# A change to a kernel

A Trainium2 kernel in raw Bass. Each change is traced through the code before it is run; then its result is given, and at the end why.

## The inputs

From the reference program:

~~~python
kernel_name = 'mk_vit_tower_d1_tok_img768_r4_bb1511'
~~~

The reference program's inputs, by name, type and shape:

~~~text
x: float32 [16, 3, 96, 96]
L0_tok_ln1_w: float32 [768]
L0_tok_ln1_b: float32 [768]
L0_tok_W: float32 [768, 192]
L0_tok_b: float32 [192]
L0_tok_ln2_w: float32 [192]
L0_tok_ln2_b: float32 [192]
L0_tok_cls: float32 [1, 192]
L0_tok_pos: float32 [37, 192]
L0_attn_gamma: float32 [192]
L0_attn_W_in: float32 [384, 192]
L0_attn_b_in: float32 [384]
L0_attn_conv_w: float32 [384, 4]
L0_attn_A: float32 [384, 16]
L0_attn_Bp: float32 [384, 16]
L0_attn_C: float32 [384, 16]
L0_attn_W_out: float32 [192, 384]
L0_attn_b_out: float32 [192]
L0_ffn_moe0_W1: float32 [192, 768]
L0_ffn_moe0_b1: float32 [768]
L0_ffn_moe0_W2: float32 [768, 192]
L0_ffn_moe0_b2: float32 [192]
L0_ffn_A1_W: float32 [5, 192, 768]
L0_ffn_A1_b: float32 [5, 768]
L0_ffn_A2_W: float32 [5, 768, 192]
L0_ffn_A2_b: float32 [5, 192]
L0_ffn_G_W: float32 [6, 192, 2]
L0_ffn_mids: int32 [64]
~~~

## The kernel

This version passes the check below. Parts that the changes do not touch are left out, as marked.

~~~python
import math
import concourse.bass as bass
from concourse import mybir
from contextlib import ExitStack
def vit_tower_kernel(nc, x, ln1_w, ln1_b, tok_W, tok_b, ln2_w, ln2_b, cls, pos,
                     gamma, W_in, b_in, conv_w, A, Bp, C, W_out, b_out,
                     m0_W1, m0_b1, m0_W2, m0_b2, A1_W, A1_b, A2_W, A2_b, G_W, out):
    F32 = mybir.dt.float32
    ALU = mybir.AluOpType
    ACT = mybir.ActivationFunctionType
    AX = mybir.AxisListType
    MUL, ADD, SUB = ALU.mult, ALU.add, ALU.subtract
    NB, NC, IMG, _ = x.shape
    P = 16
    NH = NW = IMG // P
    BH = NB * NH
    D = tok_W.shape[1]
    DL, DR = 128, D - 128
    S = NH * NW
    T = S + 1
    NS = NB * S
    E = W_in.shape[0]
# ... lines 23 to 25 left out
    NCLS = 6
    CT = NCLS * NB
    NPT = T - NCLS
    HID = m0_W1.shape[1]
    M = HID // 128
    NEXP = A1_W.shape[0]
    NLO, NHI = 3, 2
# ... lines 33 to 35 left out
    HH = HID // 2
    M2 = M // 2
    EPS5, EPS6 = 1e-5, 1e-6
    NBG = [3, 2, 3, 2, 3, 3]
    B0 = [0, 14, 3, 6, 8, 11]
    NG = len(NBG)
    ROWS = [n * S for n in NBG]
    CLS = 3 * S
    FULL = [CLS + 1] + ROWS[1:]
    FC = 6 * S + 1
    RW = 96
    XC = NS - 2 * S + RW + 2
    EO = [0, 2, 1]
# ... lines 49 to 53 left out
    QR = QB * NPT
# ... lines 55 to 60 stand in the diff
            return ctx.enter_context(nc.sbuf_tensor(name, shape, F32))
# ... lines 62 to 71 left out
        def sem(name):
            return ctx.enter_context(nc.semaphore(name))
        ident = sb("ident", [128, 128])
        ones = sb("ones", [1, 128])
# ... lines 76 to 82 stand in the diff
        vf = sb("vf", [128, S])
        tb_v = sb("tb_v", [128, 2, S])
# ... lines 85 to 95 stand in the diff
        hid_lo = within(pixel_area, M * NB * NPT, [CT, HID])
        hid_hi = within(pixel_area, M * NB * NPT + HID, [128, HID])
# ... lines 98 to 108 left out
        xr = within(line_area, 0, [BH, KC, NW, 128])
# ... lines 110 to 117 stand in the diff
        A2bc = sb("A2bc", [CT, D])
# ... lines 119 to 126 left out
        o_par = within(powr_area, M * 128 + M * CT, [128, D])
# ... lines 128 to 134 stand in the diff
        w0 = sb("w0", [128, 3])
# ... lines 136 to 138 left out
        ob = sb("ob", [CLS + 1, D])
# ... lines 140 to 142 left out
        m0b2_bc = sb("m0b2_bc", [128, D])
# ... lines 144 to 150 stand in the diff
        rs2 = sb("rs2", [128, NG])
# ... lines 152 to 158 left out
        xs = sb("xs", [CLS + 1, NG, D + DR])
# ... lines 160 to 166 stand in the diff
        dT = sb("dT", [128, 2, 2, FC])
        st4 = sb("st4", [CLS + 1, NG, 6])
# ... lines 169 to 175 stand in the diff
        perm = sb("perm", [128, NCLS // 2, NB, 2])
        A1_sb = sb("A1_sb", [128, NEXP, HID])
        A1R = sb("A1R", [128, NEXP, HH])
        A1b_lo = sb("A1b_lo", [CT, HID])
        A1b_hi = sb("A1b_hi", [128, HID])
# ... lines 181 to 187 stand in the diff
        lg = sb("lg", [CT, 2])
# ... lines 189 to 195 left out
        h3, x4 = h, xs
        o = within(xT_area, 24 * CLS, [QR, NQ, D])
        oc1, oc = xs[0:CT, 0, 0:D], xs[0:CT, 1, 0:D]
        ps = ctx.enter_context(nc.psum_tensor("ps", [128, 8, 512], F32))
        h_dram = nc.dram_tensor("h_scratch", [NB, T, D], F32).ap()
        l_ln1, l_gam, l_bin, l_ssm, l_cw, l_tokb, l_cls, l_ln2, l_pos, l_vec, l_bout, l_b2 = [sem(f"l_{n}") for n in (
# ... lines 202 to 204 left out
        l_Win, l_Wout, l_G, l_A1, l_A1b, l_A2, l_A2b, l_W1, l_W2 = [sem(f"l_{n}") for n in (
# ... lines 206 to 208 left out
        pool_step, ident_ready, const_ready, table_ready, posb_ready, perm_ready, co_ready, K_ready = [sem(n) for n in (
            "pool_step", "ident_ready", "const_ready", "table_ready", "posb_ready", "perm_ready", "co_ready",
# ... lines 211 to 218 stand in the diff
            "h_free", "h2_ready", "rc_ready", "xs_ready", "Y_ready", "u_ready", "h3_ready", "x4_ready")]
        xc_ready, gmax_ready, oc_ready, o_ready, plo_ready, phi_ready = [sem(n) for n in (
# ... lines 221 to 223 left out
        rs2_ready, rs3_ready, r_ready, KT_ready, Kh_ready, bK_ready, dT_ready, w0_ready, ob_ready, Psb_ready = [
            sem(n) for n in ("rs2_ready", "rs3_ready", "r_ready", "KT_ready", "Kh_ready", "bK_ready", "dT_ready",
                             "w0_ready", "ob_ready", "Psb_ready")]
        vcol_ready, x4T_cls, x4T_half, x4T_ready, hid_ready, hlo_ready, hhi_ready, hpar_ready, hcls_ready, gexp_ready, opar_ready = [
            sem(n) for n in (
# ... lines 229 to 241 stand in the diff
            return slice(S * B0[g], XC) if g == 1 else cols(g)
        def ycols(g):
            c0 = 2 * ROWS[g - 1] if g % 2 else 0
            return slice(c0, c0 + 2 * ROWS[g])
        PTILES = [[(0, 0, PT)], [(0, PT, PT), (0, 2 * PT, PT)],
# ... lines 247 to 250 left out
        def xbank(g):
            b = 1 + 2 * (g % 2)
            return ps[:, b:b + 2, :].rearrange("p k (s c) -> p (k s) c", s=2)[:, 0:3]
# ... lines 254 to 261 left out
        def _(sp):
# ... lines 263 to 278 left out
            load_x(2, 1)
# ... lines 280 to 286 stand in the diff
            sp.dma_start(tokb[RW + 1:RW + 2, :], tok_b.unsqueeze(0)).then_inc(l_tokb, 16)
            sp.dma_start(ln2w_bc[:, :], ln2_w.partition_broadcast(CLS)).then_inc(l_ln2, 16)
            sp.dma_start(ln2b_bc[:, :], ln2_b.partition_broadcast(CLS)).then_inc(l_ln2, 16)
# ... lines 290 to 311 stand in the diff
            def save_h3(g):
                sp.wait_ge(h3_ready, g + 1)
# ... lines 314 to 344 left out
        def _(pool):
            g_ = nc.gpsimd
            n_step = [0]
            def step(ins):
                n_step[0] += 1
                ins.then_inc(pool_step, 1)
                return n_step[0]
# ... lines 352 to 360 left out
            pool.wait_ge(pool_step, k2)
            g_.affine_select(out=blk[:, :], in_=blk[:, :], compare_op=ALU.is_ge, fill=0.0,
# ... lines 363 to 369 stand in the diff
            g_.memset(eps5[:, :], EPS5).then_inc(const_ready, 1)
            pool.wait_ge(pool_step, k)
# ... lines 372 to 374 left out
            for j in range(2):
# ... lines 376 to 381 stand in the diff
                g_.tensor_scalar(xr[:, i].rearrange("p n (y w) -> p n y w", y=HB),
# ... lines 383 to 429 left out
            def residual_scales(g):
                n = FULL[g]
                pool.wait_ge(rc_ready, g + 1)
                k = step(g_.tensor_scalar(nm3[0:n, g:g + 1], ag3[0:n, g, 0:1], -1.0, 1.0, MUL, MUL))
                g_.tensor_scalar(one3[0:n, g:g + 1], s3[0:n, g, 0:1], 1.0, 1.0, MUL, ADD).then_inc(co_ready, 1)
                pool.wait_ge(pool_step, k)
                g_.tensor_tensor(nm3[0:n, g:g + 1], nm3[0:n, g:g + 1], s3[0:n, g, 0:1], MUL).then_inc(co_ready, 1)
            def add_ob(g):
                n = FULL[g]
                pool.wait_ge(r_ready, g + 1)
                if g == 0:
                    pool.wait_ge(ob_ready, 1)
                    pool.wait_ge(l_bout, 16)
                    k = step(g_.tensor_tensor(ob[:, :], ob[:, :], bout_bc[:, :], ADD))
                    pool.wait_ge(pool_step, k)
                g_.tensor_tensor(r[0:n, g, :], r[0:n, g, :], ob[0:n, :], ADD).then_inc(rob_ready, 1)
# ... lines 446 to 459 stand in the diff
                k = step(g_.tensor_tensor(u1[:, :, 1:3], Kk[:, :, 2:0:-1],
# ... lines 461 to 463 left out
                g_.tensor_tensor(u_rep[:, :, 0:CLS].rearrange("p e (b t) -> p e b t", b=3),
# ... lines 465 to 486 stand in the diff
                g_.tensor_scalar(xcR[:, 0:3, B0[g]:b1], x4TT[:, 1, B0[g]:b1, 0:NCLS]
# ... lines 488 to 493 left out
        def _(act):
            a_ = nc.scalar
            def copy(dst, src, **kw):
                return a_.activation(dst, src, ACT.Identity, **kw)
# ... lines 498 to 534 left out
            act.wait_ge(l_gam, 48)
# ... lines 536 to 542 stand in the diff
            act.dma_start(bin_col[:, :], b_in.rearrange("(p e) -> p e", e=ET)).then_inc(l_bin, 16)
            def roots2(g):
                act.wait_ge(var2, g + 1)
                a_.activation(rs2[0:ROWS[g], g:g + 1], ve2[0:ROWS[g], g:g + 1], ACT.Sqrt).then_inc(rs2_ready, 1)
            def roots3(g):
                n = FULL[g]
                act.wait_ge(var3, g + 1)
                a_.activation(s3[0:n, g, 0:1], ag3[0:n, g, 1:2], ACT.Sqrt, bias=eps5[0:n, :]).then_inc(rs3_ready, 1)
                a_.activation(s3[0:n, g, 1:2], ag3[0:n, g, 1:2], ACT.Sqrt).then_inc(rs3_ready, 1)
            def put_r(g):
                n = FULL[g]
                act.wait_ge(co_ready, 2 * (g + 1))
                copy(r[0:n, g, :], h2[0:n, g, :], bias=nm3[0:n, g:g + 1], scale=one3[0:n, g:g + 1]
                     ).then_inc(r_ready, 1)
            def put_dT(g):
# ... lines 558 to 578 stand in the diff
                    act.wait_ge(t_O, g - g % 2 if g < 4 else g - 1)
                nt, rows = len(PTILES[g]), PTILES[g][0][2]
                copy(Psb[g % 2][0:rows, 0:nt], ps[0:rows, 5 + g % 2, 0:nt * D].rearrange("p (s d) -> p s d", s=nt)
                     ).then_inc(Psb_ready, 1)
            roots2(0)
# ... lines 584 to 602 stand in the diff
            K2b = K2.rearrange("p e s (b f) -> p e s b f", f=S)
# ... lines 604 to 640 stand in the diff
                if g == 0:
                    copy(x4TT[:, :, :, 0], src[:, :, CLS:CLS + 1].broadcast_to([128, 2, NB])).then_inc(x4T_cls, 1)
                for s in range(2):
                    ins = copy(x4TT[:, s, B0[g]:B0[g] + NBG[g], 1:T],
                               src[:, s, 0:ROWS[g]].rearrange("p (b t) -> p b t", t=S))
# ... lines 646 to 672 stand in the diff
            a_.activation(hid_hi, hid_hi, ACT.Gelu).then_inc(hhi_ready, 1)
            act.wait_ge(pads_ready, 4)
            for q in range(2):
                act.wait_ge(t_tlo, q + 1)
                copy(hid_par[:, M2 * q:M2 * (q + 1), :, 0:CT // 2],
                     ps[:, 6 + q, 0:M2 * CT].rearrange("p (m c j) -> p m j c", m=M2, j=2)).then_inc(hpar_ready, 1)
# ... lines 679 to 685 stand in the diff
            act.wait_ge(t_dnpar, 1)
            copy(o_par[:, :], ps[:, 6, 0:D]).then_inc(opar_ready, 1)
        @block.vector
        def _(dve):
            v = nc.vector
            n_step = [0]
            def step(ins):
                n_step[0] += 1
                ins.then_inc(vec_step, 1)
                return n_step[0]
            v.memset(rs2[96:128, 0:1], 1.0).then_inc(pads_ready, 1)
            v.memset(tokb[RW:RW + 2, :], 0.0).then_inc(cols_ready, 1)
            v.memset(xT[:, :, NS:], 0.0).then_inc(cols_ready, 1)
# ... lines 699 to 705 stand in the diff
# ... lines 706 to 757 left out
# ... lines 758 to 771 stand in the diff
# ... lines 772 to 774 left out
            def center(g):
                n = ROWS[g]
                dve.wait_ge(t_h, 2 * (g // 2) + 2)
                k = step(v.bn_stats(st2[0:n, g, :], hbank(g)[:, 0:D]))
                dve.wait_ge(vec_step, k)
# ... lines 780 to 785 stand in the diff
                                       SUB, MUL).then_inc(h_free, 1)
            def tokens(g):
# ... lines 788 to 795 left out
# ... lines 796 to 801 stand in the diff
                v.bn_aggr(ag3[0:n, g, :], st3[0:n, g, :]).then_inc(var3, 1)
            def normed(g):
# ... lines 804 to 812 left out
                if g < 2:
                    v.tensor_scalar(xs[0:n, g, D:], h2[0:n, g, DL:], ag3[0:n, g, 0:1], s3[0:n, g, 1:2], SUB, MUL
                                    ).then_inc(xd_ready, 1)
# ... lines 816 to 822 stand in the diff
                    v.tensor_scalar(w0[:, :], xbank(0)[:, :, FC - 1], 1.0, None, MUL).then_inc(w0_ready, 1)
# ... lines 824 to 841 left out
            def norm4(g):
                n = FULL[g]
                dve.wait_ge(t_O, g + 1)
                dve.wait_ge(rob_ready, g + 1)
                v.tensor_tensor(h3[0:n, g, :], oslot(g), r[0:n, g, :], ADD).then_inc(h3_ready, 1)
                dve.wait_ge(h3_ready, g + 1)
                k = step(v.bn_stats(st4[0:n, g, :], h3[0:n, g, :]))
                dve.wait_ge(vec_step, k)
                k = step(v.bn_aggr(ag4[0:n, g, :], st4[0:n, g, :]))
                dve.wait_ge(vec_step, k)
                v.tensor_scalar(ve4[0:n, g:g + 1], ag4[0:n, g, 1:2], EPS5, None, ADD).then_inc(var4, 1)
            def apply4(g):
                n = FULL[g]
                dve.wait_ge(rs4_ready, g + 1)
                dve.wait_ge(t_d, g + 1)
                v.tensor_scalar(x4[0:n, g, 0:D], h3[0:n, g, :], ag4[0:n, g, 0:1], rs4[0:n, g:g + 1], SUB, MUL
                                ).then_inc(x4_ready, 1)
# ... lines 859 to 894 stand in the diff
            for g in range(NG):
# ... lines 896 to 907 left out
            def finish(q):
                dve.wait_ge(t_dn, q + 1)
# ... lines 910 to 922 stand in the diff
# ... lines 923 to 956 left out
        def _(pe):
            t = nc.tensor
            def mm(out_, lhsT, rhs, start, stop):
                return t.matmul(out_, lhsT, rhs, start=start, stop=stop, skip_group_check=True)
# ... lines 961 to 996 left out
            def turn_Win_rest():
                pe.wait_ge(wT_ready, 1)
                for e in range(ET):
                    ins = t.transpose(ps[:, 6, e * 128:(e + 1) * 128], Win_sb[:, e, DL:], ident[:, :])
# ... lines 1001 to 1008 stand in the diff
# ... lines 1009 to 1023 left out
            for nw in range(NW):
                out_ = ps[0:3, nw // 3, 0:3 * BH].rearrange("p (q n) -> p n q", n=3)[:, nw % 3]
# ... lines 1026 to 1030 left out
            turn_Win_rest()
# ... lines 1032 to 1038 stand in the diff
            fold([2, 3])
            pe.wait_ge(l_Wout, 32)
            pe.wait_ge(wT_ready, 2)
# ... lines 1042 to 1056 stand in the diff
            def transform(g):
                n = ROWS[g]
                pe.wait_ge(xs_ready, g + 1)
                pe.wait_ge(*((xd_ready, g + 1) if g < 2 else (xda_ready, g - 1)))
                if g == 0:
                    pe.wait_ge(xT_ready, 6)
                elif g == 1:
                    pe.wait_ge(wT_ready, 4)
                    pe.wait_ge(vcol_ready, 1)
                else:
                    pe.wait_ge(dT_ready, g if g > 2 else 1)
                R, w = FULL[g], 2 * n + (1 if g == 0 else 0)
# ... lines 1069 to 1077 stand in the diff
                if g == 1:
# ... lines 1079 to 1091 stand in the diff
                    pe.wait_ge(Psb_ready, g - 1)
# ... lines 1093 to 1101 left out
            def invert(g):
# ... lines 1103 to 1111 left out
                R, RA = FULL[g], 2 * CLS - PT
# ... lines 1113 to 1115 left out
                elif g % 2 == 0:
# ... lines 1117 to 1128 stand in the diff
                    pe.wait_ge(x4T_ready, g)
# ... lines 1130 to 1141 left out
            for i, e in enumerate(EO):
# ... lines 1143 to 1170 stand in the diff
            turn_x4(1)
            invert(3)
            project_out(5)
            turn_x4(2)
# ... lines 1175 to 1200 stand in the diff
                ins.then_inc(t_dn, 1)
# ... lines 1202 to 1212 stand in the diff
            pe.wait_ge(l_G, 32)
            pe.wait_ge(xc_ready, NG)
            pe.wait_ge(h3_ready, NG)
# ... lines 1216 to 1256 stand in the diff
            pe.wait_ge(l_A2, 16 * NEXP)
# ... lines 1258 to 1296 left out
~~~

## The check

Each version is built for the chip and then run in the instruction-level simulator with its race detector on. The run must end, and the outputs must be finite and agree with the reference within bounds. A version can fail by a data race, a semaphore race, a deadlock, NaN or inf, wrong values, a read of memory that it has not written, or a refusal by the build. The simulator fills memory that was never written with NaN and refuses most reads of bytes that still belong to an earlier tile. The race detector takes semaphore waits and drains, with what follows from them, as order. Queue order serves between TensorE's matmuls and transposes, except in the row-tile case below; on another engine it does not order a compute instruction's write after an earlier compute instruction's read, whatever the distance. It also counts as data races, when nothing orders them, two engines on one PSUM bank and 32-partition quadrant, reads included; two matmuls from different row tiles of one tiling mode into one bank and quadrant; and two Pool instructions in which different Q7 cores both read or both write the same 16 partitions, the cores being counted from each operand's start partition. A wait on an engine's compute instruction covers its earlier compute instructions. Most reads of SBUF or PSUM bytes last written under another tensor's name are refused, padding included.

## Change 1, to the kernel above

~~~diff
--- before.py
+++ after.py
@@ -55,6 +55,7 @@
     UPB = [(0, 8), (8, 8)]
     PT = 120
     WARM, WARM2 = 7, 2
+    KP = 72
     ctx = ExitStack()
     with ctx:
         def sb(name, shape):
@@ -76,7 +77,7 @@
         table_row = sb("table_row", [1, 2])
         eps5 = sb("eps5", [128, 1])
         neg_half = sb("neg_half", [128, 1])
-        Fk = sb("Fk", [T, 2 * S + T])
+        Fk = sb("Fk", [KP, 2 * S + T])
         pt = sb("pt", [128, 3])
         blk = sb("blk", [128, 3])
         tcol = sb("tcol", [128, 1])
@@ -85,11 +86,12 @@
         tb_n = sb("tb_n", [128, 2, S])
         tb_s = sb("tb_s", [128, 2, S])
         F = sb("F", [128, FC])
-        F2 = sb("F2", [2 * S, 4 * S])
-        GW = 3 * CLS + 1 + 2 * S + 1
+        Fz = sb("Fz", [2 * S, 2 * CLS - PT + 4 * S])
+        F2 = Fz[:, 2 * CLS - PT:]
+        GW = 3 * CLS + 2 + 4 * S
         G = sb("G", [PT, GW])
         gC1, gA1, gA0 = G[:, 0:CLS], G[:, CLS:2 * CLS + 1], G[:, 2 * CLS + 1:3 * CLS + 2]
-        gB1, gB2 = G[:, CLS:CLS + 2 * S], G[:, 3 * CLS + 2:]
+        gB2, gB1 = G[:, 3 * CLS + 2:3 * CLS + 2 + 2 * S], G[:, 3 * CLS + 2 + 2 * S:GW]
         pixel_area = sb("pixel_area", [128, NC * P * IMG])
         x_sb = within(pixel_area, 0, [BH, NC, P * IMG])
         hid = within(pixel_area, 0, [128, M, NB * NPT])
@@ -110,8 +112,8 @@
         A2_sb = within(line_area, 0, [128, NEXP, M, D])
         ln1_col = sb("ln1_col", [128, 2, H2, NC])
         tokb = sb("tokb", [RW + 2, D])
-        fold_rows = sb("fold_rows", [3, D + 1])
-        vrow = sb("vrow", [M, 128])
+        fold_rows = sb("fold_rows", [KP, D + 1])
+        vrow = sb("vrow", [KP, 128])
         b1_col = sb("b1_col", [128, M])
         bin_col = sb("bin_col", [128, ET])
         gcol = sb("gcol", [128, 2])
@@ -128,7 +130,7 @@
         Gk = sb("Gk", [128, T, ET])
         Kk = sb("Kk", [128, T, ET])
         ktmp = sb("ktmp", [128, DC, T, ET])
-        KT = sb("KT", [T, E])
+        KT = sb("KT", [KP, E])
         kr = sb("kr", [128, 3, S])
         K2 = sb("K2", [128, 3, 2, CLS])
         bK = sb("bK", [128, 3, T])
@@ -144,7 +146,7 @@
         st1 = sb("st1", [BH, NW, NC, 6])
         ag1 = sb("ag1", [BH, NW, 2])
         ms1 = sb("ms1", [BH, NW, 3])
-        ms1T = sb("ms1T", [3, NS])
+        ms1T = sb("ms1T", [KP, NS])
         st2 = sb("st2", [CLS, NG, 6])
         ag2 = sb("ag2", [CLS, NG, 2])
         ve2 = sb("ve2", [CLS, NG])
@@ -160,7 +162,7 @@
         r = sb("r", [CLS + 1, NG, D])
         Win_sb = sb("Win_sb", [128, ET, D + DR])
         WoutL = sb("WoutL", [128, E])
-        WoutR = sb("WoutR", [DR, E])
+        WoutR = sb("WoutR", [128, E])
         WinT = sb("WinT", [128, E])
         WinR = sb("WinR", [128, E])
         WoutT = sb("WoutT", [128, ET, D])
@@ -169,7 +171,6 @@
         ag4 = sb("ag4", [CLS + 1, NG, 2])
         ve4 = sb("ve4", [CLS + 1, NG])
         rs4 = sb("rs4", [CLS + 1, NG])
-        nm4 = sb("nm4", [CLS + 1, NG])
         x4TT = sb("x4TT", [128, 2, NB, T])
         xcL = sb("xcL", [128, 4, NB, 2])
         xcR = sb("xcR", [128, 4, NB, 2])
@@ -181,7 +182,7 @@
         W1_sb = sb("W1_sb", [128, HID])
         W1R = sb("W1R", [128, HID])
         GL = sb("GL", [128, NCLS, 2])
-        GR = sb("GR", [DR, NCLS, 2])
+        GR = sb("GR", [128, NCLS, 2])
         h3c = sb("h3c", [CT, D])
         cmask = sb("cmask", [CT, NCLS])
         gsel = sb("gsel", [CT, NCLS, 2])
@@ -211,8 +212,8 @@
             "K_ready")]
         rob_ready, rs4_ready, xRc_ready, hq_ready, xrp_ready = [sem(n) for n in (
             "rob_ready", "rs4_ready", "xRc_ready", "hq_ready", "xrp_ready")]
-        xTv_ready, ms1Tv_ready, xd_ready, xda_ready, x4a_ready = [sem(n) for n in (
-            "xTv_ready", "ms1Tv_ready", "xd_ready", "xda_ready", "x4a_ready")]
+        xTv_ready, ms1Tv_ready, xd_ready, xda_ready = [sem(n) for n in (
+            "xTv_ready", "ms1Tv_ready", "xd_ready", "xda_ready")]
         vec_step, pads_ready, F_ready, cols_ready, nm1_ready, var1, var2, var3, var4 = [sem(n) for n in (
             "vec_step", "pads_ready", "F_ready", "cols_ready", "nm1_ready", "var1", "var2", "var3", "var4")]
         h_free, h2_ready, rc_ready, xs_ready, Y_ready, u_ready, h3_ready, x4_ready = [sem(n) for n in (
@@ -229,13 +230,17 @@
             "vcol_ready", "x4T_cls", "x4T_half",
             "x4T_ready", "hid_ready", "hlo_ready", "hhi_ready", "hpar_ready", "hcls_ready", "gexp_ready",
             "opar_ready")]
-        t_x, t_rows, t_ms1, t_h, t_w, t_K, t_Kh, t_d, t_X, t_ob, t_P, t_O, t_x4 = [sem(f"t_{n}") for n in (
-            "x", "rows", "ms1", "h", "w", "K", "Kh", "d", "X", "ob", "P", "O", "x4")]
+        t_X = [sem("t_X0"), sem("t_X1")]
+        t_x, t_rows, t_ms1, t_h, t_w, t_K, t_Kh, t_d, t_ob, t_P, t_O, t_x4 = [sem(f"t_{n}") for n in (
+            "x", "rows", "ms1", "h", "w", "K", "Kh", "d", "ob", "P", "O", "x4")]
         t_g, t_uplo, t_uphi, t_tlo, t_thi, t_dnpar, t_dncls, t_oc, t_up, t_dn = [sem(f"t_{n}") for n in (
             "g", "uplo", "uphi", "tlo", "thi", "dnpar", "dncls", "oc", "up", "dn")]
         chunks = [(c, hh) for c in range(NC) for hh in range(H2)]
         x_pix = x_sb.rearrange("p c (y n w) -> p c y n w", y=P, n=NW)
-        DN_BANK = [5, 2, 1, 3]
+        DN_BANK = [5, 1, 2, 5]
+        STEPS = [[(0, 0), (0, 1), (0, 2), (0, 3)], [(0, 4), (0, 5), (1, 0), (1, 1)], [(1, 2), (1, 3), (1, 4), (1, 5)]]
+        def upslot(s, j):
+            return ps[:, (1, 3, 1)[s] + j % 2, 248 * (j // 2):248 * (j // 2 + 1)]
         def cols(g):
             return slice(S * B0[g], S * (B0[g] + NBG[g]))
         def xcols(g):
@@ -280,7 +285,7 @@
             sp.dma_start(Win_sb[:, :, 0:D], W_in.rearrange("(p e) d -> p e d", e=ET)).then_inc(l_Win, 16)
             sp.dma_start(Win_sb[:, :, D:], W_in[:, DL:D].rearrange("(p e) d -> p e d", e=ET)).then_inc(l_Win, 16)
             sp.dma_start(WoutL[:, :], W_out[0:DL]).then_inc(l_Wout, 16)
-            sp.dma_start(WoutR[:, :], W_out[DL:D]).then_inc(l_Wout, 16)
+            sp.dma_start(WoutR[:, :], W_out[D - 128:D]).then_inc(l_Wout, 16)
             sp.dma_start(cw.rearrange("p e n -> p (e n)"), conv_w.rearrange("(p e) n -> p (e n)", e=ET)
                          ).then_inc(l_cw, 16)
             sp.wait_ge(cols_ready, 1)
@@ -290,22 +295,26 @@
             sp.dma_start(posb[0:CLS, :], pos[1:T].unsqueeze(0).broadcast_to([3, S, D])).then_inc(l_pos, 16)
             sp.dma_start(posb[CLS:CLS + 1, :], pos[0:1]).then_inc(l_pos, 16)
             sp.dma_start(h[CLS:CLS + 1, 0, :], cls).then_inc(l_cls, 16)
-            sp.dma_start(vrow[:, :], m0_b1.rearrange("(m p) -> m p", p=128)).then_inc(l_vec, 16)
+            sp.wait_ge(const_ready, 5)
+            sp.dma_start(vrow[0:M, :], m0_b1.rearrange("(m p) -> m p", p=128)).then_inc(l_vec, 16)
             sp.dma_start(bout_bc[:, :], b_out.partition_broadcast(CLS + 1)).then_inc(l_bout, 16)
             sp.dma_start(W1_sb[:, :], m0_W1[0:DL]).then_inc(l_W1, 16)
             for i in range(2):
                 sp.dma_start(W1R[DR * i:DR * (i + 1), :], m0_W1[DL:D]).then_inc(l_W1, 16)
             sp.dma_start(GL[:, :, :], G_W[:, 0:DL, :].rearrange("i p j -> p i j")).then_inc(l_G, 16)
-            sp.dma_start(GR[:, :, :], G_W[:, DL:D, :].rearrange("i p j -> p i j")).then_inc(l_G, 16)
+            sp.dma_start(GR[0:DR, :, :], G_W[:, DL:D, :].rearrange("i p j -> p i j")).then_inc(l_G, 16)
             for a in range(NEXP):
                 sp.dma_start(A1_sb[:, a], A1_W[a, 0:DL]).then_inc(l_A1, 16)
-                sp.dma_start(A1R[:, a], A1_W[a, DL:D].rearrange("p (k f) -> k p f", k=2)).then_inc(l_A1, 16)
-            sp.dma_start(A1b_lo[:, :], A1_b[0:NLO].unsqueeze(1).broadcast_to([NLO, 2 * NB, HID])).then_inc(l_A1b, 16)
-            sp.dma_start(A1b_hi[:, :], A1_b[NLO:NEXP].unsqueeze(1).broadcast_to([NHI, 64, HID])).then_inc(l_A1b, 16)
+                for k in range(2):
+                    sp.dma_start(A1R[DR * k:DR * (k + 1), a], A1_W[a, DL:D, k * HH:(k + 1) * HH]).then_inc(l_A1, 16)
             sp.dma_start(A2bc[:, :], A2_b[0:NLO].unsqueeze(1).broadcast_to([NLO, 2 * NB, D])).then_inc(l_A2b, 16)
             sp.dma_start(A2bp[:, :], A2_b[NLO:NEXP].unsqueeze(0).broadcast_to([NLO * NB, NHI, D])).then_inc(l_A2b, 16)
             sp.dma_start(m0b2_bc[:, :], m0_b2.partition_broadcast(128)).then_inc(l_b2, 16)
             sp.dma_start(W2_sb[:, :, :], m0_W2.rearrange("(m p) d -> p m d", p=128)).then_inc(l_W2, 16)
+            for a in range(NLO):
+                sp.dma_start(A1b_lo[32 * a:32 * a + 32, :], A1_b[a].partition_broadcast(32)).then_inc(l_A1b, 16)
+            for a in range(NHI):
+                sp.dma_start(A1b_hi[64 * a:64 * a + 64, :], A1_b[NLO + a].partition_broadcast(64)).then_inc(l_A1b, 16)
             sp.wait_ge(t_x, KC)
             for a in range(NEXP):
                 sp.dma_start(A2_sb[:, a], A2_W[a].rearrange("(m p) d -> p m d", p=128)).then_inc(l_A2, 16)
@@ -363,7 +372,9 @@
                              base=S - 1, pattern=[[S, 3]], channel_multiplier=-1).then_inc(table_ready, 1)
             g_.affine_select(out=ident[:, :], in_=ident[:, :], compare_op=ALU.not_equal, fill=1.0,
                              base=0, pattern=[[-1, 128]], channel_multiplier=1).then_inc(ident_ready, 1)
-            tri = Fk[:, 2 * S:]
+            tri = Fk[0:T, 2 * S:]
+            k = step(g_.memset(Fk[:, :], 0.0))
+            pool.wait_ge(pool_step, k)
             k = step(g_.memset(tri, 1.0))
             g_.memset(ones[:, :], 1.0).then_inc(const_ready, 1)
             g_.memset(neg_half[:, :], -0.5).then_inc(const_ready, 1)
@@ -376,6 +387,10 @@
                 g_.tensor_scalar(perm[:, :, :, j],
                                  ident[:, 64 * j:64 * j + CT // 2].rearrange("p (i b) -> p i b", b=NB),
                                  1.0, 1.0, MUL, MUL).then_inc(perm_ready, 1)
+            for a in (GR[:, :, :], vrow[:, :], KT[:, :], Fz[:, 0:2 * CLS - PT]):
+                k = step(g_.memset(a, 0.0))
+            pool.wait_ge(pool_step, k)
+            g_.memset(ms1T[:, :], 0.0).then_inc(const_ready, 1)
             def line_up(i):
                 c, hh = chunks[i]
                 pool.wait_ge(l_x[c][hh], 16)
@@ -446,14 +461,7 @@
             def root4(g):
                 n = FULL[g]
                 pool.wait_ge(var4, g + 1)
-                if g >= 4:
-                    g_.tensor_tensor(rs4[0:n, g:g + 1], ve4[0:n, g:g + 1], neg_half[0:n, :], ALU.pow
-                                     ).then_inc(rs4_ready, 1)
-                    return
-                k = step(g_.tensor_scalar(nm4[0:n, g:g + 1], ag4[0:n, g, 0:1], -1.0, 1.0, MUL, MUL))
-                k = step(g_.tensor_tensor(rs4[0:n, g:g + 1], ve4[0:n, g:g + 1], neg_half[0:n, :], ALU.pow))
-                pool.wait_ge(pool_step, k)
-                g_.tensor_tensor(nm4[0:n, g:g + 1], nm4[0:n, g:g + 1], rs4[0:n, g:g + 1], MUL).then_inc(rs4_ready, 1)
+                g_.tensor_tensor(rs4[0:n, g:g + 1], ve4[0:n, g:g + 1], neg_half[0:n, :], ALU.pow).then_inc(rs4_ready, 1)
             def add_cls():
                 pool.wait_ge(w0_ready, 1)
                 k = step(g_.tensor_tensor(u1[:, :, 0], Kk[:, :, 0], w0[:, 0:1].broadcast_to([128, T]), MUL))
@@ -465,22 +473,18 @@
                                  u1[:, 1:T, :].rearrange("p t e -> p e t").unsqueeze(2).broadcast_to([128, 3, 3, S]),
                                  bK[:, :, 1:T].unsqueeze(2).broadcast_to([128, 3, 3, S]), ADD).then_inc(u_ready, 1)
                 g_.tensor_tensor(u_rep[:, :, CLS], u1[:, 0, :], bK[:, :, 0], ADD).then_inc(u_ready, 1)
-            for g in range(3):
+            for g in range(4):
                 residual_scales(g)
             add_cls()
-            residual_scales(3)
             add_ob(0)
             add_ob(1)
             residual_scales(4)
-            add_ob(2)
-            add_ob(3)
-            root4(0)
             residual_scales(5)
-            add_ob(4)
-            root4(1)
-            add_ob(5)
             for g in range(2, NG):
-                root4(g)
+                add_ob(g)
+                root4(g - 2)
+            root4(4)
+            root4(5)
             for g in range(NG):
                 b1 = B0[g] + NBG[g]
                 pool.wait_ge(x4T_ready, g + 1)
@@ -536,7 +540,8 @@
             act.wait_ge(t_w, 1)
             copy(WinT[:, :], ps[:, 6, 0:E], scale=gcol[:, 0:1]).then_inc(wT_ready, 1)
             act.wait_ge(t_ms1, 1)
-            copy(ms1T.rearrange("p (q n) -> p q n", n=NW)[:, :, 0:3],
+            act.wait_ge(const_ready, 5)
+            copy(ms1T[0:3].rearrange("p (q n) -> p q n", n=NW)[:, :, 0:3],
                  ps[0:3, 0, 0:3 * BH].rearrange("p (q n) -> p q n", n=3)).then_inc(ms1T_ready, 1)
             act.wait_ge(t_w, 2)
             copy(WinR[:, :], ps[:, 6, 0:E], scale=gcol[:, 1:2]).then_inc(wT_ready, 1)
@@ -558,21 +563,12 @@
                 n = 2 * ROWS[g] + (1 if g == 0 else 0)
                 act.wait_ge(t_d, g + 1)
                 if g >= 2:
-                    act.wait_ge(t_X, 3 * (g - 1))
+                    act.wait_ge(t_X[g % 2], 3 * (g // 2))
                 copy(dT[:, g % 2, :, 0:n], dbank(g)[:, :, 0:n]).then_inc(dT_ready, 1)
             def again_xs(g):
                 n = FULL[g]
                 act.wait_ge(xs_ready, g + 1)
                 copy(xs[0:n, g, D:], xs[0:n, g, DL:D]).then_inc(xda_ready, 1)
-            def put_x4(g):
-                n = FULL[g]
-                act.wait_ge(rs4_ready, g + 1)
-                act.wait_ge(t_d, g + 1)
-                act.wait_ge(h3_ready, g + 1)
-                copy(x4[0:n, g, 0:D], h3[0:n, g, :], bias=nm4[0:n, g:g + 1], scale=rs4[0:n, g:g + 1]
-                     ).then_inc(x4a_ready, 1)
-                copy(x4[0:n, g, D:], h3[0:n, g, DL:], bias=nm4[0:n, g:g + 1], scale=rs4[0:n, g:g + 1]
-                     ).then_inc(x4a_ready, 1)
             def put_P(g):
                 act.wait_ge(t_P, g + 1)
                 if g >= 2:
@@ -584,19 +580,20 @@
             act.wait_ge(t_w, 3)
             copy(WoutT[:, 0:2, :], ps[:, 6, 0:2 * D].rearrange("p (e d) -> p e d", e=2)).then_inc(wT_ready, 1)
             roots2(1)
+            roots3(0)
             act.wait_ge(t_w, 4)
             copy(WoutT[:, 2, :], ps[:, 3, 0:D]).then_inc(wT_ready, 1)
             copy(b1_col[:, :], ps[:, 3, D:D + M]).then_inc(vcol_ready, 1)
-            roots3(0)
             act.wait_ge(t_w, 5)
             copy(G[:, :], ps[0:PT, 2, 0:GW]).then_inc(wT_ready, 1)
             roots3(1)
             put_dT(0)
+            roots2(2)
             act.wait_ge(t_K, 1)
-            copy(KT[:, :], ps[0:T, 6, 0:E]).then_inc(KT_ready, 1)
-            roots2(2)
+            copy(KT[0:T, :], ps[0:T, 6, 0:E]).then_inc(KT_ready, 1)
             put_dT(1)
             roots2(3)
+            roots3(2)
             act.wait_ge(t_Kh, 1)
             kh = ps[:, 6, 0:3 * (2 * S + T)].rearrange("p (e c) -> p e c", e=3)
             copy(kr[:, :, :], kh[:, :, 0:S], scale=1.0 / S).then_inc(Kh_ready, 1)
@@ -604,37 +601,34 @@
             for s in range(2):
                 copy(K2b[:, :, s], kh[:, :, S:2 * S].unsqueeze(2).broadcast_to([128, 3, 3, S]),
                      scale=(1.0 if s else -1.0) / S).then_inc(Kh_ready, 1)
-            roots3(2)
+            roots3(3)
             act.wait_ge(l_bin, 16)
             for i, e in enumerate(EO):
                 copy(bK[:, i, :], kh[:, i, 2 * S:], scale=bin_col[:, e:e + 1]).then_inc(bK_ready, 1)
-            roots3(3)
             again_xs(2)
+            again_xs(3)
             put_r(0)
             put_r(1)
             put_dT(2)
             put_P(0)
-            again_xs(3)
+            put_dT(3)
+            roots2(4)
+            roots2(5)
+            roots3(4)
             act.wait_ge(t_ob, 1)
             copy(ob[:, :], ps[0:CLS + 1, 5, D:2 * D]).then_inc(ob_ready, 1)
-            roots2(4)
-            put_dT(3)
-            roots2(5)
+            again_xs(4)
+            roots3(5)
             put_P(1)
-            roots3(4)
             put_r(2)
+            put_dT(4)
+            again_xs(5)
             put_r(3)
-            again_xs(4)
-            put_dT(4)
+            put_dT(5)
+            put_r(4)
             put_P(2)
-            roots3(5)
-            put_r(4)
-            again_xs(5)
             put_r(5)
-            put_x4(0)
-            put_dT(5)
             put_P(3)
-            put_x4(1)
             def put_x4T(g):
                 act.wait_ge(t_x4, g + 1)
                 src = x4bank(g)
@@ -646,27 +640,23 @@
                     if s == 0:
                         ins.then_inc(x4T_half, 1)
                 ins.then_inc(x4T_ready, 1)
-            def put_hid(u, m):
+            def put_hid(s, j):
+                u, m = STEPS[s][j]
                 b0, nb = UPB[u]
-                pi = M2 * u + m // 2
-                act.wait_ge(t_up, 2 * (pi + 1))
-                a_.activation(hid[:, m, NPT * b0:NPT * (b0 + nb)], ps[:, 1 + 2 * (pi % 2) + m % 2, 0:NPT * nb],
+                act.wait_ge(t_up, 4 * (s + 1))
+                a_.activation(hid[:, m, NPT * b0:NPT * (b0 + nb)], upslot(s, j),
                               ACT.Gelu, bias=b1_col[:, m:m + 1]).then_inc(hid_ready, 1)
             put_x4T(0)
             put_P(4)
             put_x4T(1)
-            put_x4(2)
             put_P(5)
             put_x4T(2)
-            put_x4(3)
             put_x4T(3)
-            for m in range(M):
-                put_hid(0, m)
-                if m == 3:
-                    put_x4T(4)
-                    put_x4T(5)
-            for m in range(M):
-                put_hid(1, m)
+            put_x4T(4)
+            put_x4T(5)
+            for st in range(3):
+                for j in range(4):
+                    put_hid(st, j)
             act.wait_ge(plo_ready, 1)
             a_.activation(hid_lo, hid_lo, ACT.Gelu).then_inc(hlo_ready, 1)
             act.wait_ge(phi_ready, 2)
@@ -679,7 +669,7 @@
             for q in range(2):
                 act.wait_ge(t_thi, q + 1)
                 copy(hid_cls[:, M2 * q:M2 * (q + 1)].rearrange("p m (c j) -> p m j c", j=2),
-                     ps[:, 5 * q, 0:M2 * 128].rearrange("p (m j c) -> p m j c", m=M2, j=2)[:, :, :, 0:CT // 2]
+                     ps[:, 3 + q, 0:M2 * 128].rearrange("p (m j c) -> p m j c", m=M2, j=2)[:, :, :, 0:CT // 2]
                      ).then_inc(hcls_ready, 1)
             act.wait_ge(gmax_ready, 1)
             a_.activation(g_e[:, :], g_d[:, :], ACT.Exp).then_inc(gexp_ready, 1)
@@ -699,7 +689,7 @@
             k = step(v.memset(fold_rows[:, :], 0.0))
             dve.wait_ge(ident_ready, 1)
             dve.wait_ge(vec_step, k)
-            step(v.tensor_scalar(fold_rows[:, D:D + 1], ident[0:3, 2:3], 1.0, None, MUL))
+            step(v.tensor_scalar(fold_rows[0:3, D:D + 1], ident[0:3, 2:3], 1.0, None, MUL))
             v.memset(xcR[:, 3], 0.0).then_inc(pads_ready, 1)
             v.memset(xcL[:, 3], 0.0).then_inc(pads_ready, 1)
             dve.wait_ge(table_ready, 3)
@@ -758,14 +748,16 @@
             dve.wait_ge(ident_ready, 1)
             v.tensor_scalar(F[:, FC - 1:FC], ident[:, CLS:CLS + 1], 1.0, None, MUL).then_inc(F_ready, 1)
             dve.wait_ge(F_ready, 4)
-            v.tensor_scalar(Fk[:, 0:2 * S].rearrange("p (s f) -> p s f", s=2),
+            dve.wait_ge(const_ready, 4)
+            v.tensor_scalar(Fk[0:T, 0:2 * S].rearrange("p (s f) -> p s f", s=2),
                             F[0:T, 0:6 * S].rearrange("p (s c) -> p s c", s=2)[:, :, 0:S], 1.0, None, MUL
                             ).then_inc(F_ready, 1)
             v.tensor_scalar(F2.rearrange("p (s c) -> p s c", s=2),
                             F[0:2 * S, 0:6 * S].rearrange("p (s c) -> p s c", s=2)[:, :, 0:2 * S], 1.0, None, MUL
                             ).then_inc(F_ready, 1)
             dve.wait_ge(t_ms1, 1)
-            v.tensor_scalar(ms1T.rearrange("p (q n) -> p q n", n=NW)[:, :, 3:6],
+            dve.wait_ge(const_ready, 5)
+            v.tensor_scalar(ms1T[0:3].rearrange("p (q n) -> p q n", n=NW)[:, :, 3:6],
                             ps[0:3, 1, 0:3 * BH].rearrange("p (q n) -> p q n", n=3), 1.0, None, MUL
                             ).then_inc(ms1Tv_ready, 1)
             dve.wait_ge(t_rows, 1)
@@ -780,6 +772,8 @@
                 k = step(v.bn_aggr(ag2[0:n, g, :], st2[0:n, g, :]))
                 dve.wait_ge(vec_step, k)
                 v.tensor_tensor(ve2[0:n, g:g + 1], hbank(g)[:, D:D + 1], ag2[0:n, g, 1:2], ADD).then_inc(var2, 1)
+            def take(g):
+                n = ROWS[g]
                 if g == 0:
                     dve.wait_ge(l_ln2, 32)
                 v.scalar_tensor_tensor(h[0:n, g, :], hbank(g)[:, 0:D], ag2[0:n, g, 0:1], ln2w_bc[0:n, :],
@@ -796,6 +790,8 @@
                 dve.wait_ge(h_free, g + 1)
                 v.scalar_tensor_tensor(h2[0:n, g, :], h[0:n, g, :], rs2[0:n, g:g + 1], posb[0:n, :], MUL, ADD
                                        ).then_inc(h2_ready, 1)
+            def spread(g):
+                n = FULL[g]
                 dve.wait_ge(h2_ready, g + 1)
                 k = step(v.bn_stats(st3[0:n, g, :], h2[0:n, g, :]))
                 dve.wait_ge(vec_step, k)
@@ -816,7 +812,7 @@
             def multiply(g):
                 n = ROWS[g]
                 X = xbank(g)[:, :, 0:2 * n]
-                dve.wait_ge(t_X, 3 * (g + 1))
+                dve.wait_ge(t_X[g % 2], 3 * (g // 2 + 1))
                 if g == 0:
                     dve.wait_ge(Kh_ready, 3)
                     dve.wait_ge(t_h, NG)
@@ -859,36 +855,52 @@
                 v.tensor_scalar(x4[0:n, g, D:], h3[0:n, g, DL:], ag4[0:n, g, 0:1], rs4[0:n, g:g + 1], SUB, MUL
                                 ).then_inc(x4_ready, 1)
             center(0)
+            take(0)
             center(1)
             tokens(0)
+            spread(0)
+            take(1)
             tokens(1)
             normed(0)
+            spread(1)
+            center(2)
+            take(2)
             normed(1)
-            center(2)
             center(3)
             tokens(2)
+            spread(2)
+            take(3)
             tokens(3)
             normed(2)
+            spread(3)
+            center(4)
+            normed(3)
             multiply(0)
             multiply(1)
-            normed(3)
-            center(4)
+            take(4)
             center(5)
             tokens(4)
+            spread(4)
+            take(5)
+            tokens(5)
             normed(4)
+            spread(5)
             multiply(2)
-            tokens(5)
-            norm4(0)
             normed(5)
             multiply(3)
+            norm4(0)
             norm4(1)
+            apply4(0)
+            apply4(1)
             multiply(4)
             multiply(5)
             norm4(2)
             norm4(3)
+            apply4(2)
+            apply4(3)
             norm4(4)
+            norm4(5)
             apply4(4)
-            norm4(5)
             apply4(5)
             step(v.tensor_reduce(cmask.rearrange("p (i j) -> p i j", j=2),
                                  ident[0:CT, 0:CT].rearrange("p (i b j) -> p i j b", b=NB, j=2), AX.X, ADD))
@@ -910,13 +922,13 @@
                 dve.wait_ge(hq_ready, q + 1)
                 v.tensor_tensor(o[:, q, :], ps[0:QR, DN_BANK[q], 0:D], h3q[:, q, :], ADD).then_inc(o_ready, 1)
             finish(0)
-            dve.wait_ge(l_A1b, 32)
+            dve.wait_ge(l_A1b, 16 * NEXP)
             dve.wait_ge(t_uplo, 1)
             v.tensor_tensor(hid_lo.rearrange("p (k f) -> p k f", k=2), ps[0:CT, 6:8, 0:HH],
                             A1b_lo.rearrange("p (k f) -> p k f", k=2), ADD).then_inc(plo_ready, 1)
             dve.wait_ge(t_uphi, 1)
             for k in range(2):
-                v.tensor_tensor(hid_hi[:, HH * k:HH * (k + 1)], ps[:, 5 * k, 0:HH], A1b_hi[:, HH * k:HH * (k + 1)], ADD
+                v.tensor_tensor(hid_hi[:, HH * k:HH * (k + 1)], ps[:, 3 + k, 0:HH], A1b_hi[:, HH * k:HH * (k + 1)], ADD
                                 ).then_inc(phi_ready, 1)
             dve.wait_ge(gexp_ready, 1)
             k = step(v.tensor_reduce(g_s[:, :], g_e[:, :], AX.X, ADD))
@@ -1001,8 +1013,8 @@
                 ins.then_inc(t_w, 1)
             def turn_Wout(e, bank, c0):
                 L, R = [a.rearrange("p (q e) -> p e q", e=ET)[:, e] for a in (WoutL, WoutR)]
-                t.transpose(ps[:, bank, c0:c0 + DL], L, ident[:, :])
-                return t.transpose(ps[:, bank, c0 + DL:c0 + D], R, ident[0:DR, 0:DR])
+                t.transpose(ps[:, bank, c0 + D - 128:c0 + D], R, ident[:, :])
+                return t.transpose(ps[:, bank, c0:c0 + DL], L, ident[:, :])
             turn(0)
             warm(WARM2)
             product(0, [0, 1, 2])
@@ -1032,7 +1044,7 @@
             pe.wait_ge(ms1T_ready, 1)
             pe.wait_ge(ms1Tv_ready, 1)
             pe.wait_ge(rows_ready, 1)
-            pe.wait_ge(const_ready, 4)
+            pe.wait_ge(const_ready, 5)
             fold([0, 1])
             product(4, [2, 3])
             product(5, [2, 3])
@@ -1042,15 +1054,16 @@
             turn_Wout(0, 6, 0)
             turn_Wout(1, 6, D).then_inc(t_w, 1)
             pe.wait_ge(l_vec, 16)
-            t.transpose(ps[:, 3, D:D + M], vrow[:, :], ident[0:M, 0:M])
+            t.transpose(ps[:, 3, D:D + KP], vrow[:, :], ident[0:KP, 0:KP])
             turn_Wout(2, 3, 0).then_inc(t_w, 1)
             pe.wait_ge(F_ready, 6)
             a0 = CLS + 1
             t.transpose(ps[0:CLS, 2, 0:CLS], F[0:CLS, CLS:2 * CLS], ident[0:CLS, 0:CLS])
             t.transpose(ps[0:2 * CLS - PT, 2, CLS:CLS + a0], F[0:a0, PT:2 * CLS], ident[0:a0, 0:a0])
-            mm(ps[2 * CLS - PT:PT, 2, CLS:CLS + 2 * S], F2[:, 0:2 * (PT - CLS)], ident[0:2 * S, 0:2 * S], True, True)
             t.transpose(ps[0:PT, 2, CLS + a0:CLS + 2 * a0], F[0:a0, 0:PT], ident[0:a0, 0:a0])
-            t.transpose(ps[0:PT, 2, CLS + 2 * a0:GW], F2[:, 2 * (PT - CLS):], ident[0:2 * S, 0:2 * S]).then_inc(t_w, 1)
+            b0 = CLS + 2 * a0
+            t.transpose(ps[0:PT, 2, b0:b0 + 2 * S], F2[:, 2 * (PT - CLS):], ident[0:2 * S, 0:2 * S])
+            t.transpose(ps[0:PT, 2, b0 + 2 * S:GW], Fz[:, 0:PT], ident[0:2 * S, 0:2 * S]).then_inc(t_w, 1)
             product(4, [4, 5])
             product(5, [4, 5])
             fold([4, 5])
@@ -1069,9 +1082,11 @@
                 table = F[0:R, 0:w] if NBG[g] == 3 else F2[:, :]
                 mm(dbank(g)[:, 0, 0:w], xs[0:R, g, 0:DL], table, True, True)
                 mm(dbank(g)[:, 1, 0:w], xs[0:R, g, DL:], table, True, True).then_inc(t_d, 1)
+            def width(g):
+                return 2 * ROWS[g] + (1 if g == 0 else 0)
             def project_in(g):
-                w = 2 * ROWS[g] + (1 if g == 0 else 0)
-                X = xbank(g)
+                w = width(g)
+                X, L = xbank(g), dT[:, g % 2, 0, 0:w]
                 pe.wait_ge(dT_ready, g + 1)
                 if g == 0:
                     pe.wait_ge(wT_ready, 5)
@@ -1079,13 +1094,22 @@
                     pe.wait_ge(h_free, 2)
                 if g >= 2:
                     pe.wait_ge(Y_ready, g - 1)
-                L, Rm = dT[:, g % 2, 0, 0:w], dT[:, g % 2, 1, 0:w]
                 mm(X[:, 0, 0:w], WinT[:, 0:128], L, True, False)
                 mm(X[:, 1, 0:w], WinT[:, 256:384], L, False, False)
                 mm(X[:, 2, 0:w], WinT[:, 128:256], L, True, False)
-                mm(X[:, 0, 0:w], WinR[0:DR, 0:128], Rm[0:DR], False, True).then_inc(t_X, 1)
-                mm(X[:, 2, 0:w], WinR[DR:128, 128:256], Rm[DR:128], False, True).then_inc(t_X, 1)
-                mm(X[:, 1, 0:w], WinR[0:DR, 256:384], Rm[0:DR], False, True).then_inc(t_X, 1)
+            def project_in_rest(g, i, k):
+                w, c0 = width(g), 128 * EO[i]
+                mm(xbank(g)[:, i, 0:w], WinR[DR * k:DR * (k + 1), c0:c0 + 128],
+                   dT[DR * k:DR * (k + 1), g % 2, 1, 0:w], False, True).then_inc(t_X[g % 2], 1)
+            def project_in_pair(g):
+                project_in(g)
+                project_in(g + 1)
+                project_in_rest(g, 0, 0)
+                project_in_rest(g, 2, 1)
+                project_in_rest(g, 1, 0)
+                project_in_rest(g + 1, 1, 1)
+                project_in_rest(g + 1, 0, 0)
+                project_in_rest(g + 1, 2, 1)
             def project_out(g):
                 pe.wait_ge(Y_ready, g + 1)
                 if g >= 2:
@@ -1117,12 +1141,12 @@
                     mm(out_, gA0[:, 0:R], P0[:, 0], True, False)
                     ins = mm(out_, gA1[0:RA, 0:R], P1[0:RA, 0], False, True)
                 else:
-                    mm(out_, gB1[RA:PT, 0:R], P1[RA:PT, 0], True, False)
+                    mm(out_, gB1[:, 0:R], P1[:, 0], True, False)
                     ins = mm(out_, gB2[:, 0:R], P1[:, 1], False, True)
                 ins.then_inc(t_O, 1)
             def turn_x4(g):
                 n = FULL[g]
-                pe.wait_ge(*((x4a_ready, 2 * (g + 1)) if g < 4 else (x4_ready, 2 * (g - 3))))
+                pe.wait_ge(x4_ready, 2 * (g + 1))
                 if g == 0:
                     pe.wait_ge(dT_ready, NG)
                 elif g < NG - 1:
@@ -1143,28 +1167,25 @@
                 ins = mm(ps[:, 6, (2 * S + T) * i:(2 * S + T) * (i + 1)], KT[:, e * 128:(e + 1) * 128], Fk[:, :],
                          True, True)
             ins.then_inc(t_Kh, 1)
-            project_in(0)
-            project_in(1)
+            project_in_pair(0)
             transform(2)
             project_out(0)
-            project_in(2)
+            transform(3)
+            project_in_pair(2)
             pe.wait_ge(u_ready, 2)
             pe.wait_ge(Psb_ready, 1)
             for i, e in enumerate(EO):
                 ins = mm(ps[0:CLS + 1, 5, D:2 * D], u_rep[:, i, :], WoutT[:, e, :], i == 0, i == ET - 1)
             ins.then_inc(t_ob, 1)
-            transform(3)
             project_out(1)
-            project_in(3)
+            transform(4)
             invert(0)
-            transform(4)
+            transform(5)
             pe.wait_ge(ob_ready, 1)
             project_out(2)
             invert(1)
-            project_in(4)
-            transform(5)
+            project_in_pair(4)
             project_out(3)
-            project_in(5)
             invert(2)
             turn_x4(0)
             project_out(4)
@@ -1175,26 +1196,24 @@
             invert(4)
             invert(5)
             turn_x4(3)
-            def up(u, mps):
-                b0, nb = UPB[u]
-                pe.wait_ge(x4T_ready, (4, 6)[u])
-                xl = x4TT[:, 0, b0:b0 + nb, NCLS:T]
-                for mp in mps:
-                    pi = M2 * u + mp
-                    bank = 1 + 2 * (pi % 2)
-                    if pi >= 2:
-                        pe.wait_ge(hid_ready, 2 * (pi - 1))
-                    elif pi == 1:
-                        pe.wait_ge(h3_ready, NG)
-                    for j in range(2):
-                        m = 2 * mp + j
-                        mm(ps[:, bank + j, 0:NPT * nb], W1_sb[:, m * 128:(m + 1) * 128], xl, True, False)
-                    for j in range(2):
-                        m = 2 * mp + j
-                        mm(ps[:, bank + j, 0:NPT * nb], W1R[DR * j:DR * (j + 1), m * 128:(m + 1) * 128],
-                           x4TT[DR * j:DR * (j + 1), 1, b0:b0 + nb, NCLS:T], False, True).then_inc(t_up, 1)
+            def up(s, js, last):
+                for j in js:
+                    u, m = STEPS[s][j]
+                    b0, nb = UPB[u]
+                    pe.wait_ge(x4T_ready, (4, 6)[u])
+                    mm(upslot(s, j), W1_sb[:, m * 128:(m + 1) * 128], x4TT[:, 0, b0:b0 + nb, NCLS:T], j < 2, False)
+                if not last:
+                    return
+                for j in range(4):
+                    u, m = STEPS[s][j]
+                    b0, nb = UPB[u]
+                    k = j % 2
+                    mm(upslot(s, j), W1R[DR * k:DR * (k + 1), m * 128:(m + 1) * 128],
+                       x4TT[DR * k:DR * (k + 1), 1, b0:b0 + nb, NCLS:T], False, True).then_inc(t_up, 1)
             def down(q):
-                pe.wait_ge(hid_ready, (M, 2 * M - 2, 2 * M, 2 * M)[q])
+                pe.wait_ge(hid_ready, (M, 2 * M, 2 * M, 2 * M)[q])
+                if q == 3:
+                    pe.wait_ge(o_ready, 1)
                 for m in range(M):
                     ins = mm(ps[0:QR, DN_BANK[q], 0:D], hid[:, m, QR * q:QR * (q + 1)], W2_sb[:, m, :],
                              m == 0, m == M - 1)
@@ -1202,11 +1221,14 @@
             c_main, c_rest = [a.rearrange("p i b j -> p (i b j)") for a in (xcL, xcR)]
             p_main, p_rest = [a.rearrange("p i b j -> p j (i b)") for a in (xcL, xcR)]
             pe.wait_ge(l_W1, 48)
-            up(0, [0, 1])
+            up(0, [0, 1, 2, 3], True)
             turn_x4(4)
             turn_x4(5)
-            up(0, [2])
-            up(1, [0, 1, 2])
+            pe.wait_ge(h3_ready, NG)
+            up(1, [0, 1], False)
+            up(1, [2, 3], True)
+            pe.wait_ge(hid_ready, 4)
+            up(2, [0, 1, 2, 3], True)
             pe.wait_ge(l_W2, 16)
             pe.wait_ge(Psb_ready, NG)
             down(0)
@@ -1216,41 +1238,41 @@
             mm(ps[0:CT, 0, 0:2 * NCLS], c_main[:, 0:CT], GL.rearrange("p i j -> p (i j)"),
                True, False)
             pe.wait_ge(xRc_ready, NG)
-            mm(ps[0:CT, 0, 0:2 * NCLS], c_rest[0:DR, 0:CT], GR.rearrange("p i j -> p (i j)"),
+            pe.wait_ge(const_ready, 5)
+            mm(ps[0:CT, 0, 0:2 * NCLS], c_rest[:, 0:CT], GR.rearrange("p i j -> p (i j)"),
                False, True).then_inc(t_g, 1)
-            pe.wait_ge(l_A1, 16 * 2 * NEXP)
+            pe.wait_ge(l_A1, 16 * 3 * NEXP)
             pe.wait_ge(Psb_ready, NG)
             pe.wait_ge(pads_ready, 4)
             for k in range(2):
                 for a in range(NLO):
                     mm(ps[32 * a:32 * a + 32, 6 + k, 0:HH], c_main[:, 32 * a:32 * a + 32],
                        A1_sb[:, a, k * HH:(k + 1) * HH], True, False)
+            pe.wait_ge(hid_ready, 8)
+            for k in range(2):
+                for a in range(NHI):
+                    mm(ps[64 * a:64 * a + 64, 3 + k, 0:HH], p_main[:, a],
+                       A1_sb[:, NLO + a, k * HH:(k + 1) * HH], True, False)
             for a in range(NLO):
                 for k in range(2):
                     ins = mm(ps[32 * a:32 * a + 32, 6 + k, 0:HH], c_rest[DR * k:DR * (k + 1), 32 * a:32 * a + 32],
                              A1R[DR * k:DR * (k + 1), a, :], False, True)
             ins.then_inc(t_uplo, 1)
-            pe.wait_ge(gmax_ready, 1)
-            pe.wait_ge(o_ready, 1)
-            for k in range(2):
-                for a in range(NHI):
-                    mm(ps[64 * a:64 * a + 64, 5 * k, 0:HH], p_main[:, a],
-                       A1_sb[:, NLO + a, k * HH:(k + 1) * HH], True, False)
             for a in range(NHI):
                 for k in range(2):
-                    ins = mm(ps[64 * a:64 * a + 64, 5 * k, 0:HH], p_rest[DR * k:DR * (k + 1), a],
+                    ins = mm(ps[64 * a:64 * a + 64, 3 + k, 0:HH], p_rest[DR * k:DR * (k + 1), a],
                              A1R[DR * k:DR * (k + 1), NLO + a, :], False, True)
             ins.then_inc(t_uphi, 1)
+            down(1)
             pe.wait_ge(hlo_ready, 1)
             for m in range(M):
                 ins = t.transpose(ps[:, 6 + m // M2, (m % M2) * CT:(m % M2 + 1) * CT], hid_lo[:, m * 128:(m + 1) * 128],
                                   ident[0:CT, 0:CT])
                 if m % M2 == M2 - 1:
                     ins.then_inc(t_tlo, 1)
-            down(1)
             pe.wait_ge(hhi_ready, 1)
             for m in range(M):
-                ins = t.transpose(ps[:, 5 * (m // M2), (m % M2) * 128:(m % M2 + 1) * 128],
+                ins = t.transpose(ps[:, 3 + m // M2, (m % M2) * 128:(m % M2 + 1) * 128],
                                   hid_hi[:, m * 128:(m + 1) * 128], ident[:, :])
                 if m % M2 == M2 - 1:
                     ins.then_inc(t_thi, 1)
~~~

### Trace

1. The hunks in order.
- `KP = 72`. `Fk`, `fold_rows`, `vrow`, `KT` and `ms1T` grow to 72 rows.
- `Fz` holds 96 columns plus `F2`; `G` becomes 470 wide, with `gB2` and `gB1` at its end.
- `WoutR` and `GR` take 128 rows. `nm4` and `x4a_ready` go.
- `t_X` becomes two semaphores. `DN_BANK`, `STEPS` and `upslot` are new.
- SP: `const_ready` 5 before `vrow`, split loads for `A1R`, `A1b_lo` and `A1b_hi`.
- Pool: memsets of `Fk`, `GR`, `vrow`, `KT`, `Fz`, `ms1T`; `root4` is simplified and reordered.
- ACT: waits on `const_ready` 5 and on `t_X[g % 2]`; `put_x4` goes; `put_hid` goes by step; banks 3 and 4 replace 0 and 5 for `hid_cls`.
- DVE: `center`/`take` and `tokens`/`spread` are split and reordered; `apply4` runs for all six groups.
- PE: new `turn_Wout`, G transposes, `project_in_pair`, `invert`, `up`, `down` and expert order.

2. Sizes. `STEPS` runs m to 5, so M = 6. `upslot` is 248 wide for 8 images, so NPT = 31, T = 37 and S = 36. Then CLS = 108, 2·CLS − PT = 96 and FC = 217. The `DR` pairs fill 128 partitions, so DR = 64 and D = 192.

3. Zero padding. Is every padded row written before a K = 72 read? `g_.memset(Fk[:, :], 0.0)` precedes the tri fill behind `pool_step`, and DVE writes `Fk[0:T, ...]` after `const_ready` 4. `KT`, `vrow`, `GR` and the left of `Fz` are cleared in `step` calls. A wait on the last one covers the others, and only then does the `ms1T` memset raise `const_ready`. The visible increments are ones, neg_half, eps5 and this one; the fourth of the old count lies in left-out lines. ACT, DVE, SP and PE each wait for 5 before touching these buffers. No visible Pool wait before that point depends on them, so no cycle appears. The hidden writes of `fold_rows` cannot be judged.

4. G. `gB2` is the transpose of `F2[:, 24:144]`, 72 by 120, landing at columns 326:398. `gB1` is the transpose of `Fz[:, 0:120]`, landing at 398:470: rows 0:96 zero, rows 96:120 from `F2[:, 0:24]`. `invert(1)` now multiplies all 120 rows of `P1[:, 0]`, where rows 0:96 belong to group 0 and meet zeros. `put_P` writes all 120 rows. The values hold, and 470 columns fit one bank of 512.

5. `turn_Wout`. R covers d = 64..191 and is written to c0+64:c0+192; L then overwrites c0:c0+128. The overlap 64:128 gets equal values. `vrow` now fills bank 3 columns 192:264, and `turn_Wout(2, 3, 0)` fills 0:192. The copy reads 192:198. Whether a hidden buffer uses bank 3 beyond column 198 at that time is not visible.

6. `project_in`. `xbank(g)` takes banks b and b+1 with b = 1 + 2·(g % 2), splits each bank into two halves and keeps three. So X0 is bank b columns 0:256, X1 is bank b columns 256:512, and X2 is bank b+1 columns 0:256. For g = 0, X0 and X1 are in bank 1 and X2 in bank 2; for g = 1, X0 and X1 are in bank 3 and X2 in bank 4. X1 starts with start False after X0's start True cleared the bank, so accumulation is sound.

7. Which row tile does each rest matmul use? `project_in_rest(g, i, k)` contracts partitions 64k:64k+64, so it is a K = 64 matmul in row tile k. For `project_in_pair(0)`:
- (0, i0, k0): bank 1, row tile 0.
- (0, i2, k1): bank 2, row tile 64.
- (0, i1, k0): bank 1, row tile 0.
- (1, i1, k1): bank 3, row tile 64.
- (1, i0, k0): bank 3, row tile 0.
- (1, i2, k1): bank 4, row tile 64.

Group 0 keeps one row tile per bank. Group 1 does not: X1 gets row tile 64 and X0 gets row tile 0, both in bank 3.

8. Is anything between those two? The lines are `project_in_rest(g + 1, 1, 1)` followed directly by `project_in_rest(g + 1, 0, 0)`, and the function has no wait; it only raises `t_X[g % 2]`, which PE never awaits. Each output spans 128 partitions, so all four quadrants are shared, and both are 64-row matmuls, thus one tiling mode. The differing columns, 0:144 against 256:400, do not help. The Trainium skill's PSUM page says two TensorE writes from different row tiles of one tiling mode into one bank and quadrant raise a collision or give silently wrong sums, and that software must synchronise them. Queue order is no defence here. The removed code used tile 0 for both X0 and X1 and tile 64 for X2, one tile per bank.

9. The same pairing recurs in `project_in_pair(2)` and `project_in_pair(4)`, in bank 3 for groups 3 and 5.

10. Other split contractions. In `up`, `k = j % 2` and the bank is base + j % 2, so each bank has one row tile. The expert matmuls put k in banks 6+k and 3+k, also one each. These keep the rule step 7 breaks.

11. Does a stall come first? `project_in(1)` needs `dT_ready` 2; ACT's `put_dT(1)` follows the `KT` copy, which needs only `t_K`, and `transform(1)` comes earlier on PE. `put_dT(3)` needs `t_d` 4 and `t_X[1]` at 3, both met before `project_in_pair(2)`. `multiply(0)` sits after `normed(3)`, whose roots ACT issues before `bK`. No cycle is seen up to the first pair.

12. Later banks. `up(2)` reuses banks 1 and 2 after `hid_ready` 4, the expert matmuls use banks 3 and 4 after 8, and `down(1)` uses bank 1 after 12. `down(3)` reuses bank 5 after `o_ready` 1. `A1R` loads total 3 per expert with `A1_sb`, matching `16 * 3 * NEXP`.

13. Weighing. The pair in bank 3 is certain on every schedule, since the two matmuls are adjacent with no wait. The hidden contents of bank 3 and hidden uses of `fold_rows` are only possibilities. The forecast is a data race, met first in `project_in_pair(0)`, between row tiles 64 and 0 of group 1 in PSUM bank 3.

Verdict before the run: it fails with a data race (chance of passing: 4 in 100).

### Result

The version failed with a data race.

~~~text
PsumBankConflict: PSUM bank conflict (core 0): PE WRITE(ps) and the earlier PE WRITE(ps) both use PSUM bank 3, partitions 0-31, and nothing orders them: the earlier instruction is PE instruction #131 and engine PE is only synchronized with PE instructions through #118. PSUM collision: two Tensor Engine matmuls from different row tiles (stationary operands at SBUF partitions 64 and 0, tiling mode 64x128) write the same PSUM bank quadrant (partitions 0-127 and 0-127) without ordering. The PE array runs different row tiles of one tiling mode concurrently; on trn2 this is NRT error 1004 (PSUM_COLLISION) at 4 or more fp32 columns per matmul and silently wrong sums at 1-2 columns.
Prior Instruction I-1161 :  PE Matmult out=[dt.float32@ps_set+1792:[[4096, 128], [1, 144]]] in=[dt.float32@dT_set+56203:[[868, 64], [1, 144]], dt.float32@WinR_set+24832:[[384, 64], [1, 128]]] start_tensor_calc=False stop_tensor_calc=True tile_size=(64, 128) tile_position=(64, 0)  update:S[t_X1]++1
Current Instruction I-1162 :  PE Matmult out=[dt.float32@ps_set+1536:[[4096, 128], [1, 144]]] in=[dt.float32@dT_set+651:[[868, 64], [1, 144]], dt.float32@WinR_set:[[384, 64], [1, 128]]] start_tensor_calc=False stop_tensor_calc=True tile_size=(64, 128) tile_position=(0, 0)  update:S[t_X1]++1
~~~

## Trying a fix

Steps 7 and 8 found this fault: I-1161 is `project_in_rest(g + 1, 1, 1)`, row tile 64, ps offset 1792; I-1162 is `project_in_rest(g + 1, 0, 0)`, row tile 0, offset 1536. Both write bank 3. The repair tried here gives each bank one row tile, for every pair.

~~~diff
--- before.py
+++ after.py
@@ -1109,6 +1109,6 @@
                 project_in_rest(g, 1, 0)
                 project_in_rest(g + 1, 1, 1)
-                project_in_rest(g + 1, 0, 0)
-                project_in_rest(g + 1, 2, 1)
+                project_in_rest(g + 1, 2, 0)
+                project_in_rest(g + 1, 0, 1)
             def project_out(g):
                 pe.wait_ge(Y_ready, g + 1)
~~~

X0 and X1 of the odd groups now both use row tile 64 in bank 3, and X2 alone uses tile 0 in bank 4. The tiles still alternate, and each `t_X` semaphore still gains three per group. `WinR` and `dT` likely hold the same remainder in both halves, so the values should stand. Banks 3 and 4 are reused in `up` only after the `h3_ready` wait. A fault in left-out bank users that this race hid remains possible, but success is more likely. Chance of passing: 86 in 100.

The patched version passed the check.

The run confirms the forecast for the simulator; the patched version was not run on a chip. The patch cures the fault in all three calls of `project_in_pair`, adds no wait, and gives up neither the pairing nor the alternating row tiles. No other printed place needs mending. The forecast guessed at left-out users of banks 3 and 4; the pass shows no fault there. It also took the two halves of `WinR` and `dT` as equal, which rests in part on the left-out loads of `gcol`; the values passed.

## Why change 1 failed

The rule comes from the Trainium skill's PSUM page: TensorE writes from different row tiles of one tiling mode must not share a bank and quadrant without synchronisation, and disjoint columns do not help. The old `project_in` was protected by its choice of halves, not by a wait: tile 0 for X0 and X1, tile 64 for X2. A chip would be harmed: at 144 columns the page gives error 1004.

The trace in hindsight. The forecast was right, and by the real cause. Steps 7 and 8 decided it.

Step 1 is false in calling `DN_BANK` new: the kernel before the change has it as `[5, 2, 1, 3]`, and the change only gives it other values.

Step 3 is false in "ACT, DVE, SP and PE each wait for 5 before touching these buffers": DVE writes `Fk` after `dve.wait_ge(const_ready, 4)`; its wait for 5 comes only before `ms1T`.

The failing run stopped before the repeats of step 9 in groups 3 and 5; the patched version removes them through the same function. Its pass also settles, for the simulator, the doubts on bank 3 and `fold_rows`, which rested on left-out lines, as did the fourth `const_ready` increment.

To carry over. When split-contraction matmuls are reordered or given new row halves, list bank and row tile for each one, and check that no two from different row tiles of one tiling mode, adjacent or not, write one PSUM bank and quadrant without synchronisation, even at disjoint columns.
